# A change to a kernel

A Trainium2 kernel in raw Bass. Each change is traced through the code before it is run; then its result is given, and at the end why.

## The inputs

The reference program's inputs, by name, type and shape:

~~~text
x: float32 [128, 64, 128]
adj: int32 [128, 64, 64]
L0_gnn_W: float32 [128, 128]
L0_gnn_a: float32 [256, 1]
L0_ffn_Wg: float32 [8, 128]
L0_ffn_bg: float32 [8]
L0_ffn_W1: float32 [8, 512, 128]
L0_ffn_b1: float32 [8, 512]
L0_ffn_W2: float32 [8, 128, 512]
L0_ffn_b2: float32 [8, 128]
L1_gnn_weight: float32 [3, 128, 128]
L1_gnn_w_ih: float32 [384, 128]
L1_gnn_w_hh: float32 [384, 128]
L1_gnn_b_ih: float32 [384]
L1_gnn_b_hh: float32 [384]
L1_ffn_gate_w: float32 [128, 16]
L1_ffn_gate_b: float32 [16]
L1_ffn_w1: float32 [16, 128, 256]
L1_ffn_w2: float32 [16, 128, 256]
L1_ffn_w3: float32 [16, 256, 128]
~~~

## The kernel

This version passes the check below. Parts that the changes do not touch are left out, as marked.

~~~python
import concourse.bass as bass
from concourse import mybir
from contextlib import ExitStack
F32 = mybir.dt.float32
BF16 = mybir.dt.bfloat16
I32 = mybir.dt.int32
U32 = mybir.dt.uint32
ALU = mybir.AluOpType
ACT = mybir.ActivationFunctionType
AX = mybir.AxisListType
P = 128
GRAPHS, N, D = 128, 64, 128
TOKENS = GRAPHS * N
NT = TOKENS // P
G = 4
NG = NT // G
# ... lines 17 to 22 stand in the diff
E1, H1 = 16, 256
TOPK = 2
REGION = TOKENS + P
ROW = D + 1
class Steps:
    def __init__(self, sem, names):
        self.sem, self.names = sem, names.split()
    def upto(self, name, s):
        return s * len(self.names) + (self.names.index(name) + 1)
def wait(eng, steps, name, s):
    if type(s) is int and s < 0:
        return
    eng.wait_ge(steps.sem, steps.upto(name, s))
def alone(eng, c):
    eng.nop(nofuse=True)
def behind(at, n):
    return type(at.s) is not int or at.s >= n
class At:
    def __init__(self, i, j):
        self.i, self.j = i, j
        self.s = 2 * i + j if type(i) is int else (i * 2 + j if j >= 0 else i * 2 - (-j))
# ... lines 44 to 50 left out
def tiles_of(experts):
    most = (TOKENS * TOPK - experts) // P + experts
    return -(-most // UNROLL) * UNROLL
DEBUG_STAGE = "full"
def program(nc, x, adj, gat_w, gat_wT, gat_a2, gate0_w, gate0_b, w1, b1, w2, b2,
            gnn_wT, w_ihT, w_hhT, b_ih, b_hh, gate1_w, gate1_b, w12, w3, out):
    with ExitStack() as ctx:
        def sb(name, shape, dt=F32):
            return ctx.enter_context(nc.sbuf_tensor(name, shape, dt))
        c = Shared()
        c.queue0 = nc.dram_tensor("queue0", (E0 * (REGION + P), ROW), F32, kind="Internal").ap()
        c.queue1 = nc.dram_tensor("queue1", (E1 * (REGION + P), ROW), F32, kind="Internal").ap()
        c.result0 = nc.dram_tensor("result0", (TOPK * TOKENS + 2 * E0 * P, D), F32, kind="Internal").ap()
        c.result1 = nc.dram_tensor("result1", (TOPK * TOKENS + 2 * E1 * P, D), F32, kind="Internal").ap()
        c.x = sb("x_res", [P, NT, D])
        c.ident = sb("ident", [P, P])
        c.before = sb("before", [P, P], BF16)
        c.ones = sb("ones", [P, P], BF16)
        c.iota_e = sb("iota_e", [P, E1 + 1])
        c.region = sb("region", [P, E1 + 1])
        c.carry = sb("carry", [P, E1])
        c.ids = sb("ids", [P, TOPK, NT], I32)
        c.prob = sb("prob", [P, TOPK, NT])
        c.half_neg = sb("half_neg", [P, G])
        c.pad = sb("pad", [P, 2 * E1, ROW])
# ... lines 76 to 93 stand in the diff
            experts(nc, c, 0, c.queue0, c.result0, E0, H0 // P, up, down, up_b, down_b)
        if DEBUG_STAGE == "b":
            return store(nc, c, out)
        with ExitStack() as stage:
            up = stage.enter_context(nc.sbuf_tensor("w12_sb", [D, E1 * 2 * H1], F32))
            down = stage.enter_context(nc.sbuf_tensor("w3_sb", [P, E1 * H1], F32))
            gru_and_routing(nc, c, adj, gnn_wT, w_ihT, w_hhT, b_ih, b_hh, gate1_w, gate1_b,
                            ((up, w12), (down, w3)))
            if DEBUG_STAGE in ("b", "c"):
                return store(nc, c, out)
            tile_table(nc, c, E1)
            experts(nc, c, 1, c.queue1, c.result1, E1, H1 // P, up, down, None, None)
        combine_out(nc, c, out)
def store(nc, c, out):
    with ExitStack() as ctx:
        done = ctx.enter_context(nc.semaphore("dbg"))
        block = ctx.enter_context(nc.Block())
        @block.sync
        def _(sp):
            sp.dma_start(out.rearrange("(t p) d -> p t d", p=P), c.x[:]).then_inc(done, 16)
            sp.wait_ge(done, 16)
class Shared:
    pass
def make_constants(pool, c):
    pool.memset(c.ident[:], 0.0).then_inc(c.filled, 1)
# ... lines 119 to 157 left out
        last = v.bn_stats(m.stats[:, t, :], c.x[:, at.s * G + t, :])
# ... lines 159 to 163 left out
        last = v.bn_aggr(m.mv[:, t, :], m.stats[:, t, :])
    last.then_inc(V.sem, 1)
def statistics_3(v, c, m, V, Gs, at):
# ... lines 167 to 169 left out
    v.tensor_scalar(m.vare[:], m.mv[:, :, 1], EPS, None, ALU.add).then_inc(V.sem, 1)
def rstd_and_shift(pool, c, m, V, Gs, A, at):
# ... lines 172 to 175 left out
    pool.tensor_tensor(m.shift[:], m.minus_mean[:], m.rstd[:], ALU.mult).then_inc(Gs.sem, 1)
def normalise(act, c, m, Gs, A, dst, at):
    wait(act, Gs, "shift", at.s)
    for t in range(G):
        last = act.activation(dst[:, t, 0:D], c.x[:, at.s * G + t, :], ACT.Identity,
                              bias=m.shift[:, t:t + 1], scale=m.rstd[:, t:t + 1])
# ... lines 182 to 186 left out
def route_scores(v, r, V, Q, at, experts_n, gate_b):
    s = at.s
    wait(v, Q, "scored", s)
    v.tensor_tensor(r.score[:, :, 0:experts_n], r.ps_score[:, 0:G * experts_n].rearrange("p (t e) -> p t e", t=G),
                    gate_b[:, None, :].to_broadcast([P, G, experts_n]), ALU.add).then_inc(V.sem, 1)
# ... lines 192 to 196 left out
        last = v.max(r.top[b][:, t, :], r.score[:, t, 0:experts_n])
# ... lines 198 to 201 left out
        last = v.max_index(r.where[:, t, :], r.top[b][:, t, :], r.score[:, t, 0:experts_n])
    last.then_inc(V.sem, 1)
def route_hot(v, c, r, V, QR, at, experts_n):
# ... lines 205 to 213 left out
    v.tensor_tensor(r.both[b][:], r.hot[0][b][:], r.hot[1][b][:], ALU.add).then_inc(V.sem, 1)
# ... lines 215 to 217 left out
def route_ranks(v, c, r, V, Q, at, experts_n):
# ... lines 219 to 222 left out
    v.tensor_tensor(r.rank[:], r.ps_rank[:, 0:G * experts_n].rearrange("p (t e) -> p t e", t=G),
                    carry[:, None, :].to_broadcast([P, G, experts_n]), ALU.add).then_inc(V.sem, 1)
    wait(v, V, "ranked", s)
    v.tensor_tensor(carry, r.ps_rank[:, G * experts_n:(G + 1) * experts_n], carry, ALU.add).then_inc(V.sem, 1)
    for k in range(TOPK):
        v.tensor_tensor(r.pick[k][:], r.hot[k][b][:], r.rank[:], ALU.mult).then_inc(r.picked, 1)
def route_slots(v, r, V, A, at):
    s, b = at.s, at.b
    for k in range(TOPK):
        v.wait_ge(r.picked, s * TOPK + (k + 1))
        v.tensor_reduce(r.slotf[:, k, :], r.pick[k][:], AX.X, ALU.add).then_inc(V.sem, 1)
# ... lines 234 to 238 left out
def route_vector_3(v, c, r, V, A, at):
    s = at.s
    wait(v, A, "gap_exp", s)
    v.tensor_scalar(r.den[:], r.egap[:], 1.0, None, ALU.add).then_inc(V.sem, 1)
    wait(v, V, "den", s)
    v.reciprocal(c.prob[:, 0, bass.ds(s * G, G)], r.den[:]).then_inc(V.sem, 1)
    wait(v, V, "p0", s)
    v.tensor_tensor(c.prob[:, 1, bass.ds(s * G, G)], r.egap[:], c.prob[:, 0, bass.ds(s * G, G)],
                    ALU.mult).then_inc(V.sem, 1)
def route_tensor(pe, c, r, V, VR, Q, at, experts_n):
    wait(pe, V, "both", at.s)
    wait(pe, VR, "carried", at.back(1))
    for t in range(G + 1):
        cols = r.ps_rank[:, t * experts_n:(t + 1) * experts_n]
# ... lines 253 to 256 left out
def route_buffers(sb, pb, sem, prefix, experts_n):
# ... lines 258 to 275 left out
def queue_rows(pool, c, r, V, A, queue, at, first=0, last=TOPK * G):
# ... lines 277 to 279 left out
    for k, t in [divmod(m, G) for m in range(first, last)]:
        pool.indirect_dma_start(
            out=queue, out_offset=bass.IndirectOffsetOnAxis(ap=r.slots[at.b][:, k, t:t + 1], axis=0),
            in_=r.rows[k][at.b][:, t, :], in_offset=None).then_inc(r.queued[at.b], 16)
def five_deep(eng, body):
    def step(i, j):
        groups = [At(i, j - lag) for lag in range(5)]
        if type(i) is int:
            groups = [g if 0 <= g.s < NG else None for g in groups]
        body(*groups)
    for n in range(6):
        step(n // 2, n % 2)
    with eng.Fori(3, NG // 2) as i:
        step(i, 0)
        step(i, 1)
    for n in range(4):
        step(NG // 2, n)
def load_share(sp, weights, s, loaded):
# ... lines 298 to 304 stand in the diff
        def pb(name, shape, dt=F32):
            return ctx.enter_context(nc.psum_tensor("a_" + name, shape, dt))
        def sem(name):
            return ctx.enter_context(nc.semaphore("a_" + name))
        w_sb = sb("w", [D, D + 1])
        wT_sb = sb("wT", [D, D])
        a2_sb = sb("a2", [D, 2])
        wa2_wide = sb("wa2_wide", [D, N])
        gw_sb = sb("gw", [D, E0])
        gb_sb = sb("gb", [P, E0])
        adj_sb = [sb(f"adj{b}", [P, G, N], I32) for b in range(2)]
# ... lines 316 to 331 left out
        r = route_buffers(sb, pb, sem, "r_", E0)
        ps_t = pb("ps_t", [P, GN])
        ps_h = pb("ps_h", [P, 2, GN])
# ... lines 335 to 341 left out
        loaded, next_loaded = sem("weights_loaded"), sem("next_weights_loaded")
# ... lines 343 to 358 left out
        block = ctx.enter_context(nc.Block())
        @block.sync
        def _(sp):
            for dst, src in ((w_sb[:, 0:D], gat_w), (wT_sb[:], gat_wT), (a2_sb[:], gat_a2), (gw_sb[:], gate_w),
                             (gb_sb[:], gate_b.partition_broadcast(P))):
                sp.dma_start(dst, src).then_inc(loaded, 16)
            def load(at, first):
                if not first:
                    sp.wait_ge(arrived[at.b], 32 * at.half)
                    alone(sp, c)
                    wait(sp, VM, "neg", at.back(2))
                    alone(sp, c)
                rows = x[bass.ds(at.s * GN, GN), :]
                sp.dma_start(c.x[:, bass.ds(at.s * G, G), :],
                             rows.rearrange("(t p) d -> p t d", p=P)).then_inc(arrived[at.b], 16)
                sp.dma_start(adj_sb[at.b][:], adj[bass.ds(at.s * GN, GN), :]
                             .rearrange("(t p) d -> p t d", p=P)).then_inc(arrived[at.b], 16)
                if behind(at, 2):
# ... lines 377 to 388 stand in the diff
        @block.gpsimd
        def _(pool):
            make_constants(pool, c)
            def body(g0, g1, g2, g3, g4):
                if g4:
                    queue_rows(pool, c, r, VK, AR1, c.queue0, g4, 0, 3)
                if g0:
                    rstd_and_shift(pool, c, norm1, VN1, GN1, AN1, g0)
                if g4:
                    queue_rows(pool, c, r, VK, AR1, c.queue0, g4, 3, 5)
                if g2:
                    rstd_and_shift(pool, c, norm2, VN2, GN2, AN2, g2)
                if g4:
                    queue_rows(pool, c, r, VK, AR1, c.queue0, g4, 5, 8)
            five_deep(pool, body)
        @block.vector
        def _(v):
            v.wait_ge(c.constants_made, 1)
            v.tensor_copy(c.carry[:], c.region[:, 0:E1])
# ... lines 408 to 411 left out
            def body(g0, g1, g2, g3, g4):
                if g2:
# ... lines 414 to 416 left out
                    v.tensor_tensor(z[:], ps_o[:].rearrange("p (t d) -> p t d", t=G), bc(rinv[:], D),
                                    ALU.mult).then_inc(VU.sem, 1)
# ... lines 419 to 426 left out
                if g2:
                    v.scalar_tensor_tensor(out=xz[:], in0=z[:], scalar=0.0, in1=xs,
                                           op0=ALU.max, op1=ALU.add).then_inc(VU.sem, 1)
                if g0:
                    statistics_3(v, c, norm1, VN1, GN1, g0)
                if g2:
                    wait(v, VU, "xz", g2.s)
                    wait(v, AZ, "zexp", g2.s)
                    v.scalar_tensor_tensor(out=xs, in0=zexp[:], scalar=-1.0, in1=xz[:],
                                           op0=ALU.add, op1=ALU.add).then_inc(VU.sem, 1)
                if g1:
                    wait(v, AH1, "h", g1.s)
                    wait(v, AA, "exp", g1.back(1))
                    v.tensor_tensor(e[:], ps_s[:].rearrange("p (t n) -> p t n", t=G), bc(h[:, :, D], N),
                                    ALU.add).then_inc(VA.sem, 1)
# ... lines 442 to 450 left out
                if g1:
                    wait(v, VA, "lrelu", g1.s)
                    wait(v, VM, "neg", g1.s)
                    v.tensor_tensor(e[:], e[:], neg[:], ALU.add).then_inc(VA.sem, 1)
# ... lines 455 to 459 left out
                if g0:
                    v.tensor_scalar(neg[:], adj_sb[g0.b][:], 0.0, NEG, ALU.is_le, ALU.mult).then_inc(VM.sem, 1)
# ... lines 462 to 474 left out
                if g1:
                    wait(v, AA, "exp", g1.s)
                    v.tensor_reduce(rowsum[:], pbd[:], AX.X, ALU.add).then_inc(VA.sem, 1)
# ... lines 478 to 486 left out
        def _(act):
            act.wait_ge(ready, 2)
            def body(g0, g1, g2, g3, g4):
                if g3:
                    if behind(g3, 2):
                        act.wait_ge(r.queued[g3.b], 16 * TOPK * G * g3.half)
                    normalise(act, c, norm2, GN2, AN2, r.rows[0][g3.b], g3)
                if g2:
                    wait(act, VU, "zmin", g2.s)
                    act.activation(zexp[:], zmin[:], ACT.Exp).then_inc(AZ.sem, 1)
                if g3:
                    wait(act, QR1, "turned", g3.s)
                    act.activation(rT[:], ps_r[:], ACT.Copy).then_inc(AR1.sem, 1)
                    act.activation(r.rows[1][g3.b][:, :, 0:D], r.rows[0][g3.b][:, :, 0:D],
                                   ACT.Copy).then_inc(AR1.sem, 1)
                if g0:
                    wait(act, QX, "turned", g0.back(1))
                    normalise(act, c, norm1, GN1, AN1, xn, g0)
                if g1:
                    wait(act, VA, "centred", g1.s)
                    for q in range(2):
                        rows = slice(q * N, (q + 1) * N)
                        last = act.activation(pbd[rows, :, q * N:(q + 1) * N], e[rows, :, :], ACT.Exp)
                    last.then_inc(AA.sem, 1)
                if g0:
                    wait(act, QX, "turned", g0.s)
                    act.activation(xnT[:], ps_t[:], ACT.Copy).then_inc(AX1.sem, 1)
                if g1:
                    wait(act, QA, "probs_turned", g1.s)
                    act.activation(pT[:], ps_p[:], ACT.Copy).then_inc(AA.sem, 1)
                if g0:
                    wait(act, QX, "hs", g0.s)
                    act.activation(h[:].rearrange("p (b j) d -> p b (j d)", b=2), ps_h[:, :, 0:2 * (D + 1)],
                                   ACT.Copy).then_inc(AH1.sem, 1)
                if g3:
                    wait(act, VK, "gap", g3.s)
                    act.activation(r.egap[:], r.gap[:], ACT.Exp).then_inc(AR2.sem, 1)
            five_deep(act, body)
        @block.tensor
        def _(pe):
            pe.wait_ge(c.constants_made, 1)
            pe.wait_ge(loaded, 16 * 5)
            pe.matmul(ps_t[:, 0:2], wT_sb[:], a2_sb[:], start=True, stop=True).then_inc(ready, 1)
            pe.wait_ge(ready, 2)
            def body(g0, g1, g2, g3, g4):
# ... lines 532 to 578 left out
def gru_and_routing(nc, c, adj, gnn_wT, w_ihT, w_hhT, b_ih, b_hh, gate_w, gate_b, weights):
    pairs, layers = NG // 2, 3
    with ExitStack() as ctx:
        def sb(name, shape, dt=F32):
            return ctx.enter_context(nc.sbuf_tensor("g_" + name, shape, dt))
        def pb(name, shape, dt=F32):
            return ctx.enter_context(nc.psum_tensor("g_" + name, shape, dt))
        def sem(name):
            return ctx.enter_context(nc.semaphore("g_" + name))
# ... lines 588 to 610 left out
        r = route_buffers(sb, pb, sem, "q_", E1)
# ... lines 612 to 619 left out
        loaded, ready = sem("weights_loaded"), sem("weights_ready")
        next_loaded = sem("next_weights_loaded")
# ... lines 622 to 633 left out
        QT1, QT2, QT3, QT4 = (Steps(sem(f"q_tail{k}"), n) for k, n in enumerate(("back", "turned", "scored", "ranked")))
# ... lines 635 to 648 left out
        def after(eng, s, u, back=0):
            if type(u) is int and u - back < 0:
                return
            eng.wait_ge(s, u + (1 - back))
        def after_step(eng, steps, name, u, back=0):
            if type(u) is int and u - back < 0:
                return
            eng.wait_ge(steps.sem, u * 5 + (steps.names.index(name) + 1 - 5 * back))
# ... lines 657 to 659 left out
        def _(sp):
            first = ((wT_sb[:], gnn_wT), (wi_sb[:], w_ihT), (wh_sb[:], w_hhT), (bi_sb[:], b_ih), (bh_sb[:], b_hh),
                     (gw_sb[:], gate_w), (gb_sb[:], gate_b.partition_broadcast(P)))
            for dst, src in first:
                sp.dma_start(dst, src).then_inc(loaded, 16)
# ... lines 665 to 684 left out
            sp.wait_ge(next_loaded, 16 * NG * len(weights))
# ... lines 686 to 688 left out
        def _(pool):
            def body(n, has_head, has_run, has_tail):
                if has_tail:
                    rstd_and_shift(pool, c, tail_norm, VT, GT, AT0, group(n - 1, 0))
                    rstd_and_shift(pool, c, tail_norm, VT, GT, AT0, group(n - 1, 1))
                if has_head:
                    rstd_and_shift(pool, c, head_norm, VN, GH, AN, group(n + 1, 0))
                if has_tail:
                    queue_rows(pool, c, r, VK, AT1, c.queue1, group(n - 1, 0), 0, G)
                if has_head:
                    rstd_and_shift(pool, c, head_norm, VN, GH, AN, group(n + 1, 1))
                if has_tail:
                    queue_rows(pool, c, r, VK, AT1, c.queue1, group(n - 1, 0), G)
                    queue_rows(pool, c, r, VK, AT1, c.queue1, group(n - 1, 1))
            run_steps(pool, body)
        @block.tensor
        def _(pe):
            pe.wait_ge(loaded, 16 * 7)
# ... lines 707 to 761 left out
            def body(n, has_head, has_run, has_tail):
                pa = [group(n - 1, b) for b in two] if has_tail else None
                nx = [group(n + 1, b) for b in two] if has_head else None
                if has_run:
                    run(n, 0, 0)
                if has_tail:
                    if has_run:
                        wait(pe, AH, "state", At(n, 1).s)
                    wait(pe, AT1, "rT", pa[0].s - 1)
                    tail_back(n, 0)
                if has_run:
                    run(n, 0, 1)
                if has_tail:
                    wait(pe, VT, "x3", pa[0].s)
                    tail_back(n, 1)
                    wait(pe, VK, "carried", pa[0].s - 1)
                    tail_turn(pa[0])
                if has_run:
                    run(n, 1, 0)
                if has_tail:
                    tail_score(pa[0])
                    wait(pe, VT, "x3", pa[1].s)
                    tail_turn(pa[1])
                if has_run:
                    run(n, 1, 1)
                if has_tail:
                    tail_rank(pa[0])
                    tail_score(pa[1])
                if has_run:
                    run(n, 2, 0)
                if has_tail:
                    tail_rank(pa[1])
                if has_head:
                    if has_tail:
                        wait(pe, AT1, "rT", pa[1].s)
                    head(nx[0])
                if has_run:
                    run(n, 2, 1)
                if has_head:
                    wait(pe, AH, "state", nx[0].s)
                    head(nx[1])
# ... lines 803 to 806 left out
        def _(act):
            def tok_out(n, l, b):
                u = u_of(n, l, b)
                after(act, s_turned, u)
                act.activation(tok[b][:].rearrange("p t d -> p (t d)"), ps_n[b][:], ACT.Copy).then_inc(s_tok, 1)
            def agg_out(n, l, b):
                u = u_of(n, l, b)
                after(act, s_agged, u)
                act.activation(agg[b][:], ps_n[b][:], ACT.Copy).then_inc(s_aggT, 1)
            def sigmoids(n, l, b):
# ... lines 817 to 820 left out
                act.activation(zg[b][:], ps_z[:], ACT.Sigmoid, bias=bsum[:, 1:2]).then_inc(s_sig, 1)
            def new_out(n, l, b):
                u = u_of(n, l, b)
                after_step(act, VR, "cand", u)
                act.activation(new[b][:], cand[b][:], ACT.Tanh, bias=bi_sb[:, 2:3]).then_inc(s_new, 1)
            def tail_rows(at):
                wait(act, QT2, "turned", at.s)
                wait(act, QT3, "scored", at.back(1))
                act.activation(rT[:], ps_rows[at.b][:], ACT.Copy).then_inc(AT1.sem, 1)
                act.activation(r.rows[1][at.b][:, :, 0:D], r.rows[0][at.b][:, :, 0:D], ACT.Copy).then_inc(AT1.sem, 1)
            def tail_probs(at):
                wait(act, VK, "gap", at.s)
                act.activation(c.prob[:, 0, bass.ds(at.s * G, G)], r.gap[:], ACT.Sigmoid, scale=-1.0).then_inc(AT2.sem, 1)
                act.activation(c.prob[:, 1, bass.ds(at.s * G, G)], r.gap[:], ACT.Sigmoid).then_inc(AT2.sem, 1)
            def head(at):
                wait(act, QH, "turned", at.s)
                act.activation(state[0][at.b][:], ps_m[:], ACT.Copy).then_inc(AH.sem, 1)
# ... lines 838 to 844 left out
            def body(n, has_head, has_run, has_tail):
                pa = [group(n - 1, b) for b in two] if has_tail else None
                nx = [group(n + 1, b) for b in two] if has_head else None
                order = [(l, b) for l in range(layers) for b in two]
                before_gates = {1: has_tail and (lambda: norm_tail(pa[0])), 2: has_tail and (lambda: norm_tail(pa[1])),
                                4: has_head and (lambda: norm_head(nx[0])), 5: has_head and (lambda: norm_head(nx[1]))}
                behind_tok = {2: has_tail and (lambda: tail_rows(pa[0])), 3: has_tail and (lambda: tail_rows(pa[1])),
                              5: has_head and has_run and (lambda: head(nx[0]))}
                for k, (l, b) in enumerate(order):
                    if has_run:
                        tok_out(n, l, b)
                    if has_run and k:
                        new_out(n, *order[k - 1])
                    if k == 0 and has_tail:
                        new_out(n - 1, *order[-1])
                    if k == 0 and has_run:
                        head(group(n, 1))
                    if k == 1 and has_tail and (type(n) is not int or n >= 2):
                        tail_probs(group(n - 2, 1))
                    if behind_tok.get(k):
                        behind_tok[k]()
                    if has_run:
                        agg_out(n, l, b)
                    if before_gates.get(k):
                        before_gates[k]()
                    if has_run:
                        sigmoids(n, l, b)
                    if k == 5 and has_tail:
                        tail_probs(pa[0])
                if not has_run and not has_head:
                    tail_probs(pa[1])
                if not has_run and has_head:
                    head(nx[0])
            run_steps(act, body)
        @block.vector
        def _(v):
# ... lines 881 to 886 left out
            v.tensor_tensor(bsum[:], bi_sb[:], bh_sb[:], ALU.add).then_inc(ready, 1)
            def gates_1(n, l, b):
                u = u_of(n, l, b)
                after(v, s_sig, u)
                v.scalar_tensor_tensor(out=cand[b][:], in0=ps_hn[b][:], scalar=bh_sb[:, 2:3], in1=rg[b][:],
                                       op0=ALU.add, op1=ALU.mult).then_inc(VR.sem, 1)
                after_step(v, VR, "reset", u)
                v.tensor_tensor(cand[b][:], ps_n[b][:], cand[b][:], ALU.add).then_inc(VR.sem, 1)
            def gates_2(n, l, b):
# ... lines 896 to 899 left out
                v.tensor_tensor(rg[b][:], rg[b][:], zg[b][:], ALU.mult).then_inc(VR.sem, 1)
# ... lines 901 to 904 left out
                v.tensor_tensor(state[l + 1][b][:], rg[b][:], new[b][:], ALU.add).then_inc(VR.sem, 1)
# ... lines 906 to 922 left out
            def tail_1(at):
                wait(v, QT1, "back", at.s)
                xs = c.x[:, bass.ds(at.s * G, G), :]
                v.tensor_tensor(xs, ps_m[:].rearrange("p (t d) -> p t d", t=G), xs, ALU.add).then_inc(VT.sem, 1)
# ... lines 927 to 935 left out
            def body(n, has_head, has_run, has_tail):
# ... lines 937 to 992 left out
def tile_table(nc, c, experts_n):
    tiles = tiles_of(experts_n)
    with ExitStack() as ctx:
        def sb(name, shape, dt=F32):
            return ctx.enter_context(nc.sbuf_tensor(f"t{experts_n}_" + name, shape, dt))
        held = sb("held", [1, experts_n])
        held_i = sb("held_i", [1, experts_n], I32)
        count_i = sb("count_i", [1, experts_n], I32)
# ... lines 1001 to 1004 left out
        passed = sb("passed", [1, tiles, experts_n])
        expert = sb("expert", [1, tiles])
        is_it = sb("is_it", [1, tiles, experts_n + 1])
        row = sb("row", [1, tiles])
        digits = sb("digits", [1, tiles // PACK, PACK])
        word = sb("word", [1, tiles // PACK])
        done = ctx.enter_context(nc.semaphore(f"t{experts_n}_table_step"))
        block = ctx.enter_context(nc.Block())
        @block.vector
        def _(v):
            count_of = [0]
            def link(instruction):
                count_of[0] += 1
                instruction.then_inc(done, 1)
                v.wait_ge(done, count_of[0])
            last = experts_n - 1
# ... lines 1021 to 1026 stand in the diff
            link(v.tensor_copy(held_i[:], held[:]))
            link(v.tensor_scalar(count_i[:], held_i[:], P.bit_length() - 1, None, ALU.arith_shift_right))
            link(v.tensor_copy(count[:], count_i[:]))
            link(v.tensor_tensor_scan(upto[0:1, 1:experts_n + 1], unit[:], count[:], 0.0, ALU.mult, ALU.add))
            link(v.scalar_tensor_tensor(out=base[:], in0=upto[:], scalar=-float(P),
                                        in1=c.region[0:1, 0:experts_n + 1], op0=ALU.mult, op1=ALU.add))
            link(v.tensor_tensor(passed[:], upto[0:1, None, 1:experts_n + 1].to_broadcast([1, tiles, experts_n]),
                                 bc(c.iota_j[0:1, 0:tiles], experts_n), ALU.is_le))
            link(v.tensor_reduce(expert[:], passed[:], AX.X, ALU.add))
            link(v.tensor_tensor(is_it[:], c.iota_e[0:1, None, 0:experts_n + 1].to_broadcast([1, tiles, experts_n + 1]),
                                 bc(expert[:], experts_n + 1), ALU.is_equal))
            link(v.tensor_tensor(is_it[:], is_it[:], base[0:1, None, :].to_broadcast([1, tiles, experts_n + 1]),
                                 ALU.mult))
            link(v.tensor_reduce(row[:], is_it[:], AX.X, ALU.add))
            link(v.scalar_tensor_tensor(out=c.tile_row[0:1, 0:tiles], in0=c.iota_j[0:1, 0:tiles],
                                        scalar=float(P), in1=row[:], op0=ALU.mult, op1=ALU.add))
            link(v.tensor_scalar(expert[:], expert[:], float(last), None, ALU.min))
# ... lines 1044 to 1050 stand in the diff
        self.j = self.i * UNROLL + self.k
    def done(self, back=0):
        return self.j + (1 - back) if back <= 1 else self.j - (back - 1)
    def first(self, n):
        return type(self.i) is int and self.j < n
def experts(nc, c, layer, queue, result, experts_n, chunks, up, down, up_b, down_b):
    tiles = tiles_of(experts_n)
    wide = 512
    with ExitStack() as ctx:
        def sb(name, shape, dt=F32):
            return ctx.enter_context(nc.sbuf_tensor(f"e{layer}_" + name, shape, dt))
        def pb(name, shape, dt=F32):
            return ctx.enter_context(nc.psum_tensor(f"e{layer}_" + name, shape, dt))
        def sem(name):
# ... lines 1065 to 1104 stand in the diff
            with eng.Fori(1, tiles // UNROLL) as i:
                words(i)
# ... lines 1107 to 1113 stand in the diff
        block = ctx.enter_context(nc.Block())
        @block.sync
        def _(sp):
            sp.dma_start(queue[experts_n * REGION:experts_n * (REGION + P), :].rearrange("(u p) r -> p u r", p=P),
                         c.pad[:, experts_n:2 * experts_n, :]).then_inc(padded, 16)
            for e in range(experts_n):
                at = sp.value_load(c.carry_i[0:1, e:e + 1], min_val=e * REGION, max_val=e * REGION + TOKENS)
                sp.dma_start(queue[bass.ds(at, P), :], c.pad[:, e, :]).then_inc(padded, 16)
            sp.wait_ge(padded, 16 * (experts_n + 1))
            def load(t):
                at = sp.value_load(c.tile_row[0:1, bass.ds(t.j, 1)], min_val=0,
                                   max_val=experts_n * (REGION + P) - P)
                if not t.first(UNROLL):
                    sp.wait_ge(sent[t.k % 4], (sent_of(t) - 2) * 16)
                    alone(sp, c)
                    sp.wait_ge(x_turned, t.done(UNROLL))
                    alone(sp, c)
                sp.dma_start(xq[t.k][:], queue[bass.ds(at, P), :]).then_inc(arrived[t.k], 16)
            for k in range(UNROLL):
                load(Tile(0, k))
            with sp.Fori(1, tiles // UNROLL) as i:
                for k in range(UNROLL):
# ... lines 1136 to 1159 stand in the diff
                        pe.wait_ge(xT_copied, t0.done(2))
# ... lines 1161 to 1239 stand in the diff
    return v.scalar_tensor_tensor(out=c.x[:, tile, :], in0=y[:, t, k, :],
                                  scalar=c.prob[:, k, bass.ds(tile, 1)], in1=c.x[:, tile, :],
                                  op0=ALU.mult, op1=ALU.add)
def results_of(result, s):
    return result[bass.ds(s * (TOPK * GN), TOPK * GN), :].rearrange("(t p k) d -> p t k d", p=P, k=TOPK)
def combine_out(nc, c, out):
    with ExitStack() as ctx:
        def sem(name):
            return ctx.enter_context(nc.semaphore("o_" + name))
        y = [ctx.enter_context(nc.sbuf_tensor(f"o_y{b}", [P, G, TOPK, D], F32)) for b in range(4)]
# ... lines 1250 to 1252 left out
        block = ctx.enter_context(nc.Block())
        @block.sync
        def _(sp):
            for s in range(4):
                sp.dma_start(y[s][:], results_of(c.result1, s)).then_inc(arrived[s], 16)
            with sp.Fori(1, NG // 4) as i:
# ... lines 1259 to 1276 left out
        def _(act):
            with act.Fori(0, NG) as s:
                act.wait_ge(added, s + 1)
                act.dma_start(out[bass.ds(s * GN, GN), :].rearrange("(t p) d -> p t d", p=P),
                              c.x[:, bass.ds(s * G, G), :]).then_inc(stored, 16)
            act.wait_ge(stored, 16 * NG)
def lay_out(x, adj, L0_gnn_W, L0_gnn_a, L0_ffn_Wg, L0_ffn_bg, L0_ffn_W1, L0_ffn_b1, L0_ffn_W2, L0_ffn_b2,
            L1_gnn_weight, L1_gnn_w_ih, L1_gnn_w_hh, L1_gnn_b_ih, L1_gnn_b_hh, L1_ffn_gate_w, L1_ffn_gate_b,
            L1_ffn_w1, L1_ffn_w2, L1_ffn_w3):
    import numpy as np
    a = {
        "x": x.reshape(TOKENS, D),
        "adj": adj.reshape(TOKENS, N),
        "gat_w": L0_gnn_W,
        "gat_wT": L0_gnn_W.T,
        "gat_a2": L0_gnn_a.reshape(2, D).T,
# ... lines 1293 to 1299 stand in the diff
        "w_ihT": L1_gnn_w_ih.T,
        "w_hhT": L1_gnn_w_hh.T,
        "b_ih": L1_gnn_b_ih.reshape(3, D).T,
        "b_hh": L1_gnn_b_hh.reshape(3, D).T,
        "gate1_w": L1_ffn_gate_w,
        "gate1_b": L1_ffn_gate_b,
        "w12": np.stack([L1_ffn_w1, L1_ffn_w2], axis=2).transpose(1, 0, 2, 3).reshape(D, E1 * 2 * H1),
        "w3": L1_ffn_w3.reshape(E1, H1 // P, P, D).transpose(2, 0, 1, 3).reshape(P, E1 * H1),
    }
# ... lines 1309 to 1321 left out
~~~

## The check

Each version is built for the chip and then run in the instruction-level simulator with its race detector on. The run must end, and the outputs must be finite and agree with the reference within bounds. A version can fail by a data race, a semaphore race, a deadlock, NaN or inf, wrong values, a read of memory that it has not written, or a refusal by the build. The simulator fills memory that was never written with NaN and refuses most reads of bytes that still belong to an earlier tile.

## Change 1, to the kernel above

~~~diff
--- before.py
+++ after.py
@@ -17,6 +17,7 @@
 GN = G * P
 UNROLL = 8
 PACK, BITS = 4, 4
+WORDS = 2 + UNROLL // PACK
 NEG = -9.0e15
 EPS = 1e-5
 E0, H0 = 8, 512
@@ -76,18 +77,17 @@
         c.iota_j = sb("iota_j", [1, tiles_of(E1)])
         c.digit = sb("digit", [1, PACK])
         c.tile_row = sb("tile_row", [1, tiles_of(E1)], I32)
-        c.tile_experts = sb("tile_experts", [1, tiles_of(E1) // PACK], I32)
+        c.tile_experts = sb("tile_experts", [1, tiles_of(E1) // UNROLL + 1, WORDS], I32)
         c.carry_i = sb("carry_i", [1, E1], I32)
         c.filled = ctx.enter_context(nc.semaphore("filled"))
         c.constants_made = ctx.enter_context(nc.semaphore("constants_made"))
         with ExitStack() as stage:
             up = stage.enter_context(nc.sbuf_tensor("w1_sb", [D, E0 * H0], F32))
             down = stage.enter_context(nc.sbuf_tensor("w2_sb", [P, E0 * H0], F32))
-            up_b = stage.enter_context(nc.sbuf_tensor("b1_sb", [P, E0 * H0], F32))
+            up_b = stage.enter_context(nc.sbuf_tensor("b1_sb", [P, E0 * H0 // P], F32))
             down_b = stage.enter_context(nc.sbuf_tensor("b2_sb", [P, E0 * D], F32))
-            weights = ((up, w1), (down, w2), (up_b, b1.partition_broadcast(P)),
-                       (down_b, b2.partition_broadcast(P)))
-            gat_and_routing(nc, c, x, adj, gat_w, gat_wT, gat_a2, gate0_w, gate0_b, weights)
+            weights, biases = ((up, w1), (down, w2)), ((up_b[:], b1), (down_b[:], b2.partition_broadcast(P)))
+            gat_and_routing(nc, c, x, adj, gat_w, gat_wT, gat_a2, gate0_w, gate0_b, weights, biases)
             if DEBUG_STAGE == "a":
                 return store(nc, c, out)
             tile_table(nc, c, E0)
@@ -298,7 +298,7 @@
     for dst, src in weights:
         share = dst.shape[1] // NG
         sp.dma_start(dst[:, bass.ds(s * share, share)], src[:, bass.ds(s * share, share)]).then_inc(loaded, 16)
-def gat_and_routing(nc, c, x, adj, gat_w, gat_wT, gat_a2, gate_w, gate_b, weights):
+def gat_and_routing(nc, c, x, adj, gat_w, gat_wT, gat_a2, gate_w, gate_b, weights, biases):
     with ExitStack() as ctx:
         def sb(name, shape, dt=F32):
             return ctx.enter_context(nc.sbuf_tensor("a_" + name, shape, dt))
@@ -377,12 +377,14 @@
                     load_share(sp, weights, at.back(2), next_loaded)
             load(At(0, 0), True)
             load(At(0, 1), True)
+            for dst, src in biases:
+                sp.dma_start(dst, src).then_inc(loaded, 16)
             with sp.Fori(1, NG // 2) as i:
                 load(At(i, 0), False)
                 load(At(i, 1), False)
             for s in (NG - 2, NG - 1):
                 load_share(sp, weights, s, next_loaded)
-            sp.wait_ge(loaded, 16 * 5)
+            sp.wait_ge(loaded, 16 * (5 + len(biases)))
             sp.wait_ge(next_loaded, 16 * NG * len(weights))
             for b in range(2):
                 sp.wait_ge(r.queued[b], 16 * TOPK * G * (NG // 2))
@@ -1021,6 +1023,7 @@
             region = c.region[0:1, 0:experts_n]
             v.tensor_copy(c.carry_i[0:1, 0:experts_n], c.carry[0:1, 0:experts_n])
             v.memset(unit[:], 1.0)
+            v.memset(c.tile_experts[:], 0)
             v.memset(upto[0:1, 0:1], 0.0)
             link(v.scalar_tensor_tensor(out=held[:], in0=c.carry[0:1, 0:experts_n], scalar=float(P - 1),
                                         in1=region, op0=ALU.add, op1=ALU.subtract))
@@ -1044,7 +1047,10 @@
             link(v.tensor_tensor(digits[:], expert[:].rearrange("p (w q) -> p w q", q=PACK),
                                  c.digit[0:1, None, :].to_broadcast([1, tiles // PACK, PACK]), ALU.mult))
             link(v.tensor_reduce(word[:], digits[:], AX.X, ALU.add))
-            link(v.tensor_copy(c.tile_experts[0:1, 0:tiles // PACK], word[:]))
+            rounds = tiles // UNROLL
+            own = word[:].rearrange("p (i q) -> p i q", q=UNROLL // PACK)
+            v.tensor_copy(c.tile_experts[0:1, 0:rounds, 1:WORDS - 1], own)
+            link(v.tensor_copy(c.tile_experts[0:1, 1:rounds + 1, 0:1], own[:, :, UNROLL // PACK - 1:]))
 class Tile:
     def __init__(self, i, k):
         self.i, self.k = i + k // UNROLL if k >= 0 or type(i) is int else i - (-(k // UNROLL)), k % UNROLL
@@ -1065,40 +1071,35 @@
             return ctx.enter_context(nc.semaphore(f"e{layer}_" + name))
         xq = [sb(f"xq{k}", [P, ROW]) for k in range(UNROLL)]
         xT = [sb(f"xT{b}", [P, P]) for b in range(2)]
-        h = [sb(f"h{b}", [P, chunks * P]) for b in range(2)]
+        up_of = [sb(f"up_of{b}", [P, wide]) for b in range(2)]
         th = sb("th", [P, H1])
         gated = [sb(f"gated{b}", [P, H1]) for b in range(2)]
         hT = [sb(f"hT{b}", [P, chunks * P]) for b in range(2)]
         y = [sb(f"y{k}", [P, D]) for k in range(4)]
         ps_x = [pb(f"ps_x{b}", [P, 512]) for b in range(2)]
         ps_h = [pb(f"ps_h{b}", [P, wide]) for b in range(2)]
-        ps_hT = [pb(f"ps_hT{b}", [P, 512]) for b in range(2)]
         ps_y = [pb(f"ps_y{b}", [P, 512]) for b in range(2)]
         padded = sem("padded")
         arrived = [sem(f"arrived{k}") for k in range(UNROLL)]
-        x_turned, xT_copied, h_made, h_ready = sem("x_turned"), sem("xT_copied"), sem("h_made"), sem("h_ready")
-        h_tanh, h_gated = sem("h_tanh"), sem("h_gated")
-        h_turned, hT_copied, y_made, y_copied = sem("h_turned"), sem("hT_copied"), sem("y_made"), sem("y_copied")
+        x_turned, xT_copied, h_made, hT_ready = sem("x_turned"), sem("xT_copied"), sem("h_made"), sem("hT_ready")
+        up_copied = sem("up_copied")
+        h_tanh, h_gated, y_made, y_copied = sem("h_tanh"), sem("h_gated"), sem("y_made"), sem("y_copied")
         sent = [sem(f"sent{k}") for k in range(4)]
-        per = UNROLL // PACK
         def steps(eng, body, weights_used=False):
-            held = {}
+            held = []
             def step(i, k):
-                lagged = [Tile(i, k - lag) for lag in range(4)]
-                for lag, t in enumerate(lagged):
-                    t.held = held.get((k - lag) // PACK)
+                lagged = [Tile(i, k - lag) for lag in range(3)]
+                if weights_used:
+                    for lag, t in enumerate(lagged):
+                        t.held = held[0][(k - lag) // PACK + 1]
                 if type(i) is int:
                     lagged = [t if 0 <= t.j < tiles else None for t in lagged]
                 body(*lagged)
             def words(i):
-                if not weights_used:
-                    return
-                for q in range(-1, per):
-                    at = i * per + q if q >= 0 else i * per - 1
-                    if type(i) is int and not 0 <= at < tiles // PACK:
-                        continue
-                    held[q] = eng.value_load(c.tile_experts[0:1, bass.ds(at, 1)], min_val=0,
-                                             max_val=(1 << (BITS * PACK)) - 1)
+                if weights_used:
+                    row = c.tile_experts[0:1, bass.ds(i, 1), :].rearrange("p i w -> p (i w)")
+                    held[:] = [nc.values_load_multi_w_load_instructions(
+                        row, engines=[eng.engine], min_val=0, max_val=(1 << (BITS * PACK)) - 1)[1]]
             words(0)
             for k in range(UNROLL):
                 step(0, k)
@@ -1107,7 +1108,7 @@
                 for k in range(UNROLL):
                     step(i, k)
             words(tiles // UNROLL)
-            for k in range(3):
+            for k in range(2):
                 step(tiles // UNROLL, k)
         def sent_of(t):
             return t.i * (UNROLL // 4) + (t.k // 4 + 1)
@@ -1136,24 +1137,23 @@
                     load(Tile(i, k))
         @block.gpsimd
         def _(pool):
-            def send(t):
-                if t is None:
+            def send(t0, t1, t2):
+                if t2 is None:
                     return
-                pool.wait_ge(y_copied, t.done())
+                pool.wait_ge(y_copied, t2.done())
                 alone(pool, c)
                 pool.indirect_dma_start(
-                    out=result, out_offset=bass.IndirectOffsetOnAxis(ap=xq[t.k][:, D:ROW].bitcast(U32), axis=0),
-                    in_=y[t.k % 4][:], in_offset=None).then_inc(sent[t.k % 4], 16)
-            steps(pool, lambda t0, t1, t2, t3: send(t3))
+                    out=result, out_offset=bass.IndirectOffsetOnAxis(ap=xq[t2.k][:, D:ROW].bitcast(U32), axis=0),
+                    in_=y[t2.k % 4][:], in_offset=None).then_inc(sent[t2.k % 4], 16)
+            steps(pool, send)
             for k in range(4):
                 pool.wait_ge(sent[k], 16 * tiles // 4)
         def expert_of(t):
             return (t.held >> (BITS * (t.k % PACK))) & (experts_n - 1)
         @block.tensor
         def _(pe):
-            def body(t0, t1, t2, t3):
-                e1 = expert_of(t1) if t1 else None
-                e3 = expert_of(t3) if t3 else None
+            def body(t0, t1, t2):
+                e2 = expert_of(t2) if t2 else None
                 if t0:
                     pe.wait_ge(arrived[t0.k], 16 * (t0.i + 1))
                     if not t0.first(2):
@@ -1161,79 +1161,81 @@
                     pe.transpose(ps_x[t0.k % 2][:, 0:P], xq[t0.k][:, 0:D], c.ident[:]).then_inc(x_turned, 1)
                 if t1:
                     pe.wait_ge(xT_copied, t1.done())
+                    pe.wait_ge(up_copied, t1.done())
                     if not t1.first(2):
-                        pe.wait_ge(h_ready, t1.done(2))
-                    pe.matmul(ps_h[t1.k % 2][:], xT[t1.k % 2][:], up[:, bass.ds(e1 * wide, wide)],
-                              start=True, stop=True).then_inc(h_made, 1)
+                        pe.wait_ge(hT_ready, t1.done(2))
+                    for q in range(wide // P):
+                        last = pe.matmul(ps_h[t1.k % 2][:, q * P:(q + 1) * P],
+                                         up_of[t1.k % 2][:, q * P:(q + 1) * P], xT[t1.k % 2][:],
+                                         start=True, stop=True)
+                    last.then_inc(h_made, 1)
                 if t2:
-                    pe.wait_ge(h_ready, t2.done())
+                    pe.wait_ge(hT_ready, t2.done())
                     if not t2.first(2):
-                        pe.wait_ge(hT_copied, t2.done(2))
+                        pe.wait_ge(y_copied, t2.done(2))
                     for q in range(chunks):
-                        last = pe.transpose(ps_hT[t2.k % 2][:, q * P:(q + 1) * P],
-                                            h[t2.k % 2][:, q * P:(q + 1) * P], c.ident[:])
-                    last.then_inc(h_turned, 1)
-                if t3:
-                    pe.wait_ge(hT_copied, t3.done())
-                    if not t3.first(2):
-                        pe.wait_ge(y_copied, t3.done(2))
-                    for q in range(chunks):
-                        last = pe.matmul(ps_y[t3.k % 2][:, 0:D], hT[t3.k % 2][:, q * P:(q + 1) * P],
-                                         down[:, bass.ds(e3 * (chunks * P) + q * P, P)],
+                        last = pe.matmul(ps_y[t2.k % 2][:, 0:D], hT[t2.k % 2][:, q * P:(q + 1) * P],
+                                         down[:, bass.ds(e2 * (chunks * P) + q * P, P)],
                                          start=(q == 0), stop=(q == chunks - 1))
                     last.then_inc(y_made, 1)
             steps(pe, body, True)
         @block.scalar
         def _(act):
-            def body(t0, t1, t2, t3):
+            def body(t0, t1, t2):
+                if t1 and layer == 0:
+                    e1 = expert_of(t1)
                 if t0:
                     act.wait_ge(x_turned, t0.done())
                     if not t0.first(2):
                         act.wait_ge(h_made, t0.done(2))
                     act.activation(xT[t0.k % 2][:], ps_x[t0.k % 2][:, 0:P], ACT.Copy).then_inc(xT_copied, 1)
+                if t1 and layer == 0:
+                    act.wait_ge(h_made, t1.done())
+                    if not t1.first(2):
+                        act.wait_ge(y_made, t1.done(2))
+                    for q in range(chunks):
+                        cols = slice(q * P, (q + 1) * P)
+                        last = act.activation(hT[t1.k % 2][:, cols], ps_h[t1.k % 2][:, cols], ACT.Relu,
+                                              bias=up_b[:, bass.ds(e1 * chunks + q, 1)])
+                    last.then_inc(hT_ready, 1)
                 if t1 and layer == 1:
                     act.wait_ge(h_made, t1.done())
                     if not t1.first(1):
                         act.wait_ge(h_gated, t1.done(1))
                     act.activation(th[:], ps_h[t1.k % 2][:, 0:H1], ACT.Tanh, scale=0.5).then_inc(h_tanh, 1)
-                if t2:
-                    act.wait_ge(h_turned, t2.done())
-                    if not t2.first(2):
-                        act.wait_ge(y_made, t2.done(2))
-                    act.activation(hT[t2.k % 2][:], ps_hT[t2.k % 2][:, 0:chunks * P],
-                                   ACT.Relu if layer == 0 else ACT.Copy).then_inc(hT_copied, 1)
-            steps(act, body)
+                if t0 and layer == 1:
+                    act.activation(up_of[t0.k % 2][:], up[:, bass.ds(expert_of(t0) * wide, wide)],
+                                   ACT.Copy).then_inc(up_copied, 1)
+            steps(act, body, True)
         @block.vector
         def _(v):
-            def body(t0, t1, t2, t3):
-                if layer == 0:
-                    e1 = expert_of(t1) if t1 else None
-                    e3 = expert_of(t3) if t3 else None
-                if t1 and layer == 0:
-                    v.wait_ge(h_made, t1.done())
-                    if not t1.first(2):
-                        v.wait_ge(h_turned, t1.done(2))
-                    v.tensor_tensor(h[t1.k % 2][:], ps_h[t1.k % 2][:], up_b[:, bass.ds(e1 * wide, wide)],
-                                    ALU.add).then_inc(h_ready, 1)
+            def body(t0, t1, t2):
+                if t2 and layer == 0:
+                    e2 = expert_of(t2)
+                if t0 and layer == 0:
+                    if not t0.first(2):
+                        v.wait_ge(h_made, t0.done(2))
+                    v.tensor_copy(up_of[t0.k % 2][:], up[:, bass.ds(expert_of(t0) * wide, wide)]
+                                  ).then_inc(up_copied, 1)
                 if t1 and layer == 1:
                     v.wait_ge(h_tanh, t1.done())
                     v.scalar_tensor_tensor(out=gated[t1.k % 2][:], in0=th[:], scalar=1.0, in1=ps_h[t1.k % 2][:, 0:H1],
                                            op0=ALU.add, op1=ALU.mult).then_inc(h_gated, 1)
                     v.wait_ge(h_gated, t1.done())
                     if not t1.first(2):
-                        v.wait_ge(h_turned, t1.done(2))
-                    v.scalar_tensor_tensor(out=h[t1.k % 2][:], in0=gated[t1.k % 2][:], scalar=0.5,
+                        v.wait_ge(y_made, t1.done(2))
+                    v.scalar_tensor_tensor(out=hT[t1.k % 2][:], in0=gated[t1.k % 2][:], scalar=0.5,
                                            in1=ps_h[t1.k % 2][:, H1:2 * H1], op0=ALU.mult,
-                                           op1=ALU.mult).then_inc(h_ready, 1)
-                if t3:
-                    v.wait_ge(y_made, t3.done())
-                    if not t3.first(4):
-                        v.wait_ge(sent[t3.k % 4], (sent_of(t3) - 1) * 16)
+                                           op1=ALU.mult).then_inc(hT_ready, 1)
+                if t2:
+                    v.wait_ge(y_made, t2.done())
+                    if not t2.first(4):
+                        v.wait_ge(sent[t2.k % 4], (sent_of(t2) - 1) * 16)
                     if layer == 0:
-                        v.tensor_tensor(y[t3.k % 4][:], ps_y[t3.k % 2][:, 0:D], down_b[:, bass.ds(e3 * D, D)],
+                        v.tensor_tensor(y[t2.k % 4][:], ps_y[t2.k % 2][:, 0:D], down_b[:, bass.ds(e2 * D, D)],
                                         ALU.add).then_inc(y_copied, 1)
                     else:
-                        v.tensor_copy(y[t3.k % 4][:], ps_y[t3.k % 2][:, 0:D]).then_inc(y_copied, 1)
+                        v.tensor_copy(y[t2.k % 4][:], ps_y[t2.k % 2][:, 0:D]).then_inc(y_copied, 1)
             steps(v, body, layer == 0)
 def combine(v, c, y, t, k, g):
     tile = g * G + t
@@ -1293,7 +1295,7 @@
         "gate0_w": L0_ffn_Wg.T,
         "gate0_b": L0_ffn_bg,
         "w1": L0_ffn_W1.transpose(2, 0, 1).reshape(D, E0 * H0),
-        "b1": L0_ffn_b1.reshape(E0 * H0),
+        "b1": L0_ffn_b1.reshape(E0 * H0 // P, P).T,
         "w2": L0_ffn_W2.reshape(E0, D, H0 // P, P).transpose(3, 0, 2, 1).reshape(P, E0 * H0),
         "b2": L0_ffn_b2.reshape(E0 * D),
         "gnn_wT": L1_gnn_weight.transpose(2, 0, 1).reshape(D, 3 * D),
~~~

### Trace

1. The hunks in order.
 - `WORDS = 2 + UNROLL // PACK` gives 4.
 - `tile_experts` becomes `[1, tiles_of(E1)//8 + 1, 4]`. `up_b` shrinks to `[P, 32]`. The weights list is split into `weights` (w1, w2) and `biases` (b1, b2).
 - `gat_and_routing` takes `biases`.
 - The sync stream of `gat_and_routing` issues two bias DMAs that increment `loaded`, and its final wait becomes `16 * (5 + len(biases))`.
 - `tile_table` clears `tile_experts`, then writes it by rounds with two copies.
 - `experts` drops `h`, `ps_hT` and the semaphores `h_ready`, `h_turned` and `hT_copied`. It adds `up_of`, `up_copied` and `hT_ready`, and its pipeline goes from four lags to three.
 - The gpsimd, tensor, scalar and vector streams are rewritten for that pipeline.
 - `b1` is laid out as `reshape(32, 128).T`.

2. Table shapes. With 16 experts, (16384 - 16)//128 + 16 = 143, rounded up to 144 tiles, so 18 rounds and 19 rows. With 8 experts, 127 + 8 = 135, rounded up to 136 tiles, so 17 rounds. `own` is `[1, rounds, 2]`. The first copy fills columns 1:3 of rows 0 to rounds-1. The second fills column 0 of rows 1 to rounds with the previous round's last word. The closing `words(tiles // UNROLL)` reads row 18 or 17, which exists. Its other columns come from `v.memset(c.tile_experts[:], 0)`, so no unwritten byte is read.

3. Word index. `held[0][(k - lag) // PACK + 1]` with k = 0, lag 2 gives -2//4 + 1 = 0, the previous round's last word. k = 3 gives 1, k = 4 gives 2, and k = 7 gives 2. Does a shift use the right digit? `t.k` is (k - lag) modulo 8, so k = 0, lag 1 gives t.k = 7 and digit 3 of the previous word, which is correct. In the tail, k = 0 runs t1 and t2 and k = 1 runs t2 = tiles - 1, so `range(2)` drains three lags. The builder helper `values_load_multi_w_load_instructions` is not printed; only the `[1]` of its result is indexed.

4. Orientation of the product. The Trainium skill's TensorE page says a matmul computes lhsT.T @ rhs. `up_of` block q is [D, 128 units] and `xT` is [D, tokens], so `ps_h` block q is [units, tokens], already what `hT` needs. `down` follows with contraction over units. For layer 0, `up_b` column e*4 + q, partition p, is b1[e*512 + q*128 + p], matching the bias `e1 * chunks + q`. For layer 1, `w12` stacks 256 + 256 columns, so `ps_h[:, 0:H1]` is the tanh half and the rest is the multiplier. The values agree.

5. Four matmuls with `start=True` into one bank. Does a later start destroy an earlier block? The skill's PSUM page says that bits and not data are cleared, and each block is a one-matmul group over disjoint columns. Nothing accumulates, so this closes. A bank holds 512 fp32, which is the width of `ps_h`.

6. Pipeline waits, at step n. PE transposes n after `xT_copied` reaches tile n-2. It multiplies n-1 after `xT_copied`, `up_copied` and `hT_ready` of n-3, then n-2 after `hT_ready` of n-2 and `y_copied` of n-4. For layer 0, ACT writes `hT` after `y_made` of n-3, and DVE writes `up_of` after `h_made` of n-2. For layer 1, ACT's copy of `up_of` stands behind `act.wait_ge(h_made, t0.done(2))` in the same body. DVE's last read of `ps_h` raises `hT_ready`, and ACT's tanh read is before it through `h_tanh`. Is there a cycle? PE at step n needs `up_copied` of n-1, issued by ACT (layer 1) or DVE (layer 0) in step n-1, so the order descends and no engine waits on its own future.

7. Operands. The second `scalar_tensor_tensor` reads `gated` from SBUF and one half of `ps_h`, so it has only one PSUM input. The ACT bias is a [P, 1] SBUF column. Gpsimd reads `y` and `xq` only. `xq[k]` is reloaded after `(sent_of(t) - 2) * 16`, which is the send of tile j - 8, and after `x_turned`. Space falls: `b1_sb` goes from 16 KiB to 128 bytes per partition, and `ps_hT` leaves PSUM.

8. The bias DMAs. The sync stream first issues five DMAs:
`sp.dma_start(dst, src).then_inc(loaded, 16)`
This brings `loaded` to 80. Then come `load(At(0, 0), True)` and `load(At(0, 1), True)`, where `if not first:` skips the waits. Then:
`for dst, src in biases: sp.dma_start(dst, src).then_inc(loaded, 16)`
These are the sixth and seventh increments on the same semaphore, for a total of 112.

9. Who waits on `loaded`? The final sync wait now asks for 112, the full total, so it closes for `up_b` and `down_b`. The head of the tensor stream is printed and unchanged:
`pe.wait_ge(loaded, 16 * 5)`
followed by `pe.matmul(ps_t[:, 0:2], wT_sb[:], a2_sb[:], ...)`. Before the change 80 was the total, so it meant all five had landed. Now 80 is five sixteens out of seven. Can the bias increments stand in for one of the first five?

10. Test for an ordering. The bias DMAs would have to be issued after PE's wait passed, or after `loaded` reached 80. Between the first loop and the bias loop the sync stream prints no wait: both `load` calls have `first` true, and `behind(at, 2)` is false for s = 0 and 1. So all seven may be in flight together. Does the shared SP queue order them? The skill's DMA page says completion is not FIFO per issuing engine, and that two in-flight DMAs sharing a semaphore can satisfy a count before the earlier one has fully landed. For example, `gat_wT` may still lack an engine's share while `b1` supplies the missing counts, and PE passes at 80.

11. Are partial counts used safely elsewhere? `arrived[b]` is waited to `32 * at.half` by the sync stream before the next load on it. `next_loaded` and `padded` are waited on only at their totals. So nothing else mixes DMAs beneath a partial threshold; `loaded` is the one that does.

12. Result of the weighing. The table, orientation, banks and pipeline waits close. The one fault is `pe.wait_ge(loaded, 16 * 5)`, which different sets of increments can meet. It is present at the start of the first block, before any expert code runs. The unordered read of `wT_sb` and `a2_sb` is its consequence, so a data race is the second reading. The forecast is a semaphore race on `loaded`. The remaining doubt is whether the checker treats DMAs of one queue as completing in order.

Verdict before the run: it fails with a semaphore race (chance of passing: 14 in 100).

### Result

The version failed with a semaphore race.

~~~text
SemaphoreRace: PE (I-2173) waits for semaphore $105 a_weights_loaded >= 80, which can be met by SP (I-52) (incremented it to 16), SP (I-53) (incremented it to 32), SP (I-54) (incremented it to 48), SP (I-55) (incremented it to 64), SP (I-56) (incremented it to 80) and also by SP (I-53) (incremented it to 32), SP (I-54) (incremented it to 48), SP (I-55) (incremented it to 64), SP (I-56) (incremented it to 80), SP (I-61) (incremented it to 96): on hardware the wait may pass after either.
~~~

## Trying a fix

Steps 8 to 10 found this: PE (I-2173) waits for `a_weights_loaded` >= 80; I-52 to I-56 are the five first loads, and I-61, counted to 96, is the first bias load standing in for I-52. The biases need their own semaphore, which also protects any left-out wait on `loaded`.

~~~diff
--- before.py
+++ after.py
@@ -341,4 +341,5 @@
         r.ps_rank = ps_q[:, G * E0:G * E0 + (G + 1) * E0]
         loaded, next_loaded = sem("weights_loaded"), sem("next_weights_loaded")
+        biases_loaded = sem("biases_loaded")
         arrived = [sem(f"arrived{b}") for b in range(2)]
         ready = sem("weights_ready")
@@ -379,5 +380,5 @@
             load(At(0, 1), True)
             for dst, src in biases:
-                sp.dma_start(dst, src).then_inc(loaded, 16)
+                sp.dma_start(dst, src).then_inc(biases_loaded, 16)
             with sp.Fori(1, NG // 2) as i:
                 load(At(i, 0), False)
@@ -385,5 +386,6 @@
             for s in (NG - 2, NG - 1):
                 load_share(sp, weights, s, next_loaded)
-            sp.wait_ge(loaded, 16 * (5 + len(biases)))
+            sp.wait_ge(loaded, 16 * 5)
+            sp.wait_ge(biases_loaded, 16 * len(biases))
             sp.wait_ge(next_loaded, 16 * NG * len(weights))
             for b in range(2):
~~~

`loaded` again ends at 80, so only the five first loads together can meet PE's wait. `biases_loaded` is awaited only at its total of 32, before the block ends and `experts` reads `up_b` and `down_b`. One more semaphore is taken, a small risk. The larger doubt is a second fault in the rewritten expert pipeline, which the first run may have stopped short of; its printed waits balance. Chance of passing: 84 in 100.

The patched version passed the check.

The run confirms that the separate semaphore removes the race and that no second fault showed in the simulator; the patched version was not run on a chip. The patch cures the fault: bias loads stay early, and the cost is one semaphore. Raising PE's wait to `16 * (5 + len(biases))` would be another place, but PE would then also wait for biases it does not read. Whether the left-out lines hold another wait on `loaded` is not shown.

## Why change 1 failed

A wait for at least a count of DMA increments is safe from an increment that it did not count only where that increment is ordered after the wait or after the increments that it counted. The bias increments were ordered after neither. Before the change nothing printed but the five first loads incremented `loaded`, so 80 was the full total; that protected the wait.

The rule agrees with the Trainium skill's DMA page, on which in-flight DMAs sharing a semaphore can fill a count early. By that page a chip could multiply weights that have not landed (not run).

The trace in hindsight. Steps 8 to 10 decided it. The result settles the doubt of step 12: the checker does not order the completions of these DMAs of one queue, since its second set omits the first load.

Step 3, "k = 4 gives 2", holds for lag 0 only; lags 1 and 2 give 1. The same step leaves an unprinted builder helper open; the patched version shows that it builds and gives right values here.

Step 11 concludes "nothing else mixes DMAs" without testing `sent` and `r.queued`, which also have waits below their final totals, and with lines left out. On `sent` the printed lines keep one send in flight per semaphore.

Step 7, "Space falls", holds for SBUF in layer 0 only: in layer 1 the two `up_of` buffers of 512 columns replace two `h` buffers of `chunks * P` = 256, which is 2 KiB more per partition.

To carry over. When a change adds increments to a semaphore that counts DMAs, find every wait on it, in every engine: a wait at the old total becomes a partial count, which is safe only where the new increments are ordered after that wait or after the increments that it counted.
